# A change to a kernel

A Trainium2 kernel in raw Bass. Each change is traced through the code before it is run; then its result is given, and at the end why.

## The inputs

From the reference program:

~~~python
kernel_name = 'mk_gnn_ffn_d1_gnn_r8_48fb08'
~~~

The reference program's inputs, by name, type and shape:

~~~text
x: float32 [12500, 256]
src: int32 [200000]
dst: int32 [200000]
L0_gnn_Wl: float32 [256, 256]
L0_gnn_bl: float32 [256]
L0_gnn_Wr: float32 [256, 256]
L0_gnn_br: float32 [256]
L0_gnn_att: float32 [8, 32]
L0_gnn_bias: float32 [256]
L0_gnn_gamma: float32 [256]
L0_gnn_beta: float32 [256]
L0_ffn_W1: float32 [256, 1024]
L0_ffn_b1: float32 [1024]
L0_ffn_Wg: float32 [1024, 8]
L0_ffn_bg: float32 [8]
L0_ffn_Wd: float32 [8, 1024, 256]
L0_ffn_bd: float32 [8, 256]
~~~

## The kernel

This version passes the check below. Parts that the changes do not touch are left out, as marked.

~~~python
from contextlib import ExitStack
import concourse.bass as bass
from concourse import mybir
P = 128
F32 = mybir.dt.float32
F32R = mybir.dt.float32r
BF16 = mybir.dt.bfloat16
I32 = mybir.dt.int32
ALU = mybir.AluOpType
ACT = mybir.ActivationFunctionType
AX = mybir.AxisListType
EPS = 1e-5
NEG = -1e30
NODES, EDGES, D = 12500, 200000, 256
HEADS, HD = 8, 32
HS = HD + 1
C = 12
BLOCK = P * C
RING = 3
# ... lines 20 to 25 left out
SW = HEADS * HS + HEADS
XW = D + HEADS
def setup(nc, src, dst, src_pad, dst_pad, xr_d, st_d, rows_d, tabf_d, tabi_d):
    with ExitStack() as ctx:
        sb = lambda n, s, d=F32: ctx.enter_context(nc.sbuf_tensor(n, s, d))
        sem = lambda n: ctx.enter_context(nc.semaphore(n))
# ... lines 32 to 87 left out
            def then(ins):
                n[0] += 1
                ins.then_inc(v, 1)
                dve.wait_ge(v, n[0])
# ... lines 92 to 120 left out
def edges(nc, att, xl_d, xr_d, src_pad, dst_pad, st_d, tabf_d, tabi_d):
    with ExitStack() as ctx:
        sb = lambda n, s, d=F32: ctx.enter_context(nc.sbuf_tensor(n, s, d))
        ps = lambda n, s, d=F32: ctx.enter_context(nc.psum_tensor(n, s, d))
        sem = lambda n: ctx.enter_context(nc.semaphore(n))
# ... lines 126 to 145 left out
        consts = sem("consts2"); cz = sem("cz2"); oz = sem("oz"); attin = sem("attin")
# ... lines 147 to 165 left out
        def _(sp):
# ... lines 167 to 174 left out
            W = tab[0:1, 0, :]
# ... lines 176 to 202 left out
                def slot(k, r, u, a, b, c, ahead_idx=True, ahead_win=True):
                    if ahead_idx:
                        sp.wait_ge(xl_in[r], 16 * C * (u + 1))
                        settle()
                        load_idx(k + 3, r, extra)
                    if ahead_win:
                        q = (r + 2) % RING
                        if not (isinstance(k, int) and k == k0):
                            sp.wait_ge(xrp_made, k)
                            sp.wait_ge(rel_made, 2 * k)
                            settle()
                        load_window(k + 2, q, extra)
                    if c:
                        q = (r + 1) % RING
                        sp.wait_ge(new_made, k - 1)
                        settle()
                        sp.dma_start(st_d[rows(window(k - 2)), :], new[:, q, :]).then_inc(stored[q], 16)
                        sp.wait_ge(stored[q], 16 * (u + 1 if r >= 2 else u))
                        settle()
                    if b:
                        q = (r + 2) % RING
                        if not (isinstance(k, int) and k - 1 == k0):
                            pass
                        load_state(k - 1, q) if not (isinstance(k, int) and k - 1 == k0) else None
# ... lines 227 to 424 left out
        def _(pe):
# ... lines 426 to 435 left out
            def slot(k, r, u, a, b, c, ahead=True):
# ... lines 437 to 453 left out
                def scores(k, g, half):
                    if half == 0:
                        pe.wait_ge(s_made, 6 * k + 2 * g + 2)
                    for c_ in range(2 * half, 2 * half + 2):
                        j = 4 * g + c_
                        for h in range(2):
                            last = pe.matmul(ps_e[:, HEADS * j:HEADS * j + HEADS], s[:, h, P * j:P * j + P], att_sb[:, h, :], start=h == 0, stop=h == 1)
                    if half == 1:
                        last.then_inc(e_made, 1)
                def sums(j0, j1):
                    for j in range(j0, j1):
                        last = pe.matmul(psa[:, 0:HEADS * HS], hot[:, qc, j, :].bitcast(F32), px[:, qc, j, :, :].rearrange("p h f -> p (h f)"), start=j == 0, stop=j == C - 1)
# ... lines 466 to 497 left out
                if b:
                    pe.wait_ge(rl_made, k)
                    for j in range(C):
                        last = pe.matmul(ps_v[:, j, :, :], hot[:, qb, j, :], rh[:, j, :, :], start=True, stop=True)
# ... lines 502 to 507 left out
                if b:
                    pe.wait_ge(ml_made, k)
                    for j in range(C):
                        last = pe.matmul(ps_m[:, j, :, :], hotTb[:, qb, P * j:P * j + P], mh[:], start=True, stop=True)
# ... lines 512 to 525 left out
def project(nc, x, Wl, Wr, bl, br, att, xn_d, xl_d, xr_d):
    T = 4
    ROWS = T * P
    GROUPS = -(-NODES // ROWS)
    with ExitStack() as ctx:
        sb = lambda n, s, d=F32: ctx.enter_context(nc.sbuf_tensor(n, s, d))
        ps = lambda n, s, d=F32: ctx.enter_context(nc.psum_tensor(n, s, d))
        sem = lambda n: ctx.enter_context(nc.semaphore(n))
        xb = sb("xb", [P, 2, T, D]); xnb = sb("xnb", [P, 2, T, D]); xT = sb("xT", [P, 2, 2, ROWS])
        W = sb("W", [P, 2, 2 * D]); bias = sb("bias", [P, 2, D]); att_row = sb("att_row", [P, 2, D]); att_02 = sb("att_02", [P, 2, D])
        lr = sb("lr", [P, 2, T, 2, XW]); weighted = sb("weighted", [P, T, 2, D])
        stats = sb("stats", [P, T, 6]); mv = sb("mv", [P, 2, T, 2]); ve = sb("ve", [P, 2, T]); half = sb("half", [P, T]); rstd = sb("rstd", [P, 2, T])
        ident = sb("ident", [P, P]); ones = sb("ones", [P, P])
        psT = ps("psT", [P, 2, 2, 512]); psY = ps("psY", [P, T, 512])
        consts = sem("consts"); cones = sem("cones"); wload = sem("wload"); att_made = sem("att_made")
# ... lines 541 to 575 left out
            def slot(g, b, u):
                if not is_last(g, 1):
                    normed(g + 1, 1 - b, u + b)
                sp.wait_ge(lr_made, g + 1)
                if is_last(g, 1):
                    sp.wait_ge(lr_out[1 - b], 32 * u)
                sp.dma_start(rows(xl_d, g), lr[:, b, :, 0, :]).then_inc(lr_out[b], 16)
                sp.dma_start(rows(xr_d, g), lr[:, b, :, 1, :]).then_inc(lr_out[b], 16)
# ... lines 584 to 601 left out
            def slot(g, b, u):
                for q in range(T):
                    if q == 3 and not is_last(g, 2):
                        inverse_deviation(g + 2, b)
                    pool.wait_ge(biased, T * g + q + 1)
                    if not (isinstance(g, int) and g == 0):
                        pool.wait_ge(lr_made, g)
                    pool.tensor_tensor(weighted[:, q, :, :], lr[:, b, q, :, 0:D], att_02[:], ALU.mult).then_inc(weighted_made, 1)
            groups(pool, slot)
        @block.vector
        def _(dve):
            def statistics(g, b, u):
# ... lines 614 to 622 left out
                for q in range(T):
                    last = dve.bn_aggr(mv[:, b, q, :], stats[:, q, :])
# ... lines 625 to 627 left out
            def normalise(g, b, u):
# ... lines 629 to 632 left out
                for q in range(T):
                    last = dve.tensor_scalar(xnb[:, b, q, :], xb[:, b, q, :], mv[:, b, q, 0:1], rstd[:, b, q:q + 1], ALU.subtract, ALU.mult)
# ... lines 635 to 646 left out
            def slot(g, b, u):
                if not (isinstance(g, int) and g < 2):
                    dve.wait_ge(lr_out[b], 32 * u)
                add_bias(g, b, 0)
                if not is_last(g, 1):
                    normalise(g + 1, 1 - b, u + b)
                add_bias(g, b, 1)
                head_sums(g, b, 0)
                add_bias(g, b, 2)
                if not is_last(g, 2):
                    statistics(g + 2, b, u + 1)
                add_bias(g, b, 3)
                head_sums(g, b, 1)
                head_sums(g, b, 2)
                head_sums(g, b, 3).then_inc(lr_made, 1)
            groups(dve, slot)
        @block.scalar
        def _(act):
            def copy_turned(g, b):
                act.wait_ge(turned, g + 1)
                if not (isinstance(g, int) and g < 2):
                    act.wait_ge(y_made, T * (g - 1))
                for h in range(2):
                    act.copy(xT[:, b, h, :], psT[:, b, h, :]).then_inc(xT_made, 1)
            copy_turned(0, 0)
            def slot(g, b, u):
                if not is_last(g, 1):
                    copy_turned(g + 1, 1 - b)
            groups(act, slot)
        @block.tensor
        def _(pe):
            pe.wait_ge(consts, 2)
            def turn(g, b):
                pe.wait_ge(xn_made, g + 1)
                if not (isinstance(g, int) and g < 2):
                    pe.wait_ge(xT_made, 2 * (g - 1))
                for q in range(T):
                    for h in range(2):
                        last = pe.transpose(psT[:, b, h, P * q:P * q + P], xnb[:, b, q, P * h:P * h + P], ident[:])
                last.then_inc(turned, 1)
            turn(0, 0)
            pe.wait_ge(wload, 8 * 16)
            def slot(g, b, u):
                pe.wait_ge(xT_made, 2 * (g + 1))
                for q in range(T):
                    if q == 2 and not is_last(g, 1):
                        turn(g + 1, 1 - b)
                    if not (isinstance(g, int) and g == 0):
                        pe.wait_ge(biased, T * (g - 1) + q + 1)
                    for h in range(2):
                        last = pe.matmul(psY[:, q, :], xT[:, b, h, P * q:P * q + P], W[:, h, :], start=h == 0, stop=h == 1)
                    last.then_inc(y_made, 1)
            groups(pe, slot)
HID, EXPERTS = 1024, 8
HC = HID // P
T4 = 4
GROUP = T4 * P
GROUPS = -(-NODES // GROUP)
LAST0 = NODES - GROUP
REPEATED = (GROUPS - 1) * GROUP - LAST0
CAP = (NODES // P + 2) * P
RW = D + 4
ETILES = (NODES + EXPERTS * (P - 1)) // P
ROUTED = EXPERTS * CAP + P
NOWHERE = float(1 << 20)
def nodes(nc, x, bias, gamma, beta, W1, b1, Wg, bg, xn_d, st_d, routed_d, etab_d):
    with ExitStack() as ctx:
# ... lines 714 to 742 stand in the diff
            r0 = rows(g)
            return a[bass.ds(r0, GROUP), :].rearrange("(t p) c -> p t c", p=P)
        @block.sync
        def _(sp):
            rb = lambda a, n: a.rearrange("(o c) -> o c", o=1).to_broadcast([P, n])
            sp.dma_start(bias_r[:], rb(bias, D)).then_inc(wload, 16)
            sp.dma_start(gamma_r[:], rb(gamma, D)).then_inc(wload, 16)
            sp.dma_start(beta_r[:], rb(beta, D)).then_inc(wload, 16)
            sp.dma_start(bg_r[:], rb(bg, EXPERTS)).then_inc(wload, 16)
            sp.dma_start(w1[:], W1.rearrange("(k p) c -> p k c", p=P)).then_inc(wload, 16)
            sp.dma_start(wg[:], Wg.rearrange("(k p) c -> p k c", p=P)).then_inc(wload, 16)
            with nc.allow_non_contiguous_dma(reason="bias by hidden unit"):
                sp.dma_start(b1c[:], b1.rearrange("(k p) -> p k", p=P)).then_inc(wload, 16)
            def load(g, b):
# ... lines 757 to 773 stand in the diff
                sp.dma_start(etab_d[1, :, None], eti[0:ETILES, 1:2]).then_inc(tstored, 16)
            sp.dma_start(routed_d[EXPERTS * CAP:ROUTED, :], pad[:]).then_inc(tstored, 16)
            sp.wait_ge(tstored, 48)
        @block.gpsimd
        def _(pool):
            pool.memset(ones[:], 1.0).then_inc(cz, 1)
            pool.memset(half[:], -0.5).then_inc(consts, 1)
            pool.memset(valid[:], 1.0).then_inc(cz, 1)
            pool.iota(pid[:], [[0, 1]], base=0, channel_multiplier=1, allow_small_or_imprecise_dtypes=True).then_inc(consts, 1)
            pool.iota(nodei[:], [[P, T4]], base=0, channel_multiplier=1, allow_small_or_imprecise_dtypes=True).then_inc(consts, 1)
            pool.iota(cap0[:], [[CAP, EXPERTS]], base=0, channel_multiplier=0, allow_small_or_imprecise_dtypes=True).then_inc(consts, 1)
            pool.iota(prio[:], [[-1, EXPERTS]], base=EXPERTS, channel_multiplier=0, allow_small_or_imprecise_dtypes=True).then_inc(consts, 1)
            pool.iota(j128[:], [[0, 1]], base=0, channel_multiplier=P, allow_small_or_imprecise_dtypes=True).then_inc(consts, 1)
            pool.wait_ge(cz, 2)
            pool.affine_select(out=ident[:], in_=ones[:], compare_op=ALU.is_equal, fill=0.0, base=0, pattern=[[-1, P]], channel_multiplier=1).then_inc(consts, 1)
            pool.affine_select(out=tri[:], in_=ones[:], compare_op=ALU.is_gt, fill=0.0, base=0, pattern=[[1, P]], channel_multiplier=-1).then_inc(consts, 1)
            pool.affine_select(out=valid[:], in_=ones[:, 0:T4], compare_op=ALU.is_ge, fill=0.0, base=-REPEATED, pattern=[[P, T4]], channel_multiplier=1).then_inc(consts, 1)
            def rsqrt(g, n):
                pool.wait_ge(vp, 2 * g + n + 1)
                pool.tensor_tensor(rstd[:], ve[:], half[:], ALU.pow).then_inc(rst, 1)
            def scatter(g, b):
                pool.wait_ge(pos_done, g + 1)
                pool.sem_inc(dpassed, 1)
# ... lines 797 to 813 stand in the diff
            pool.wait_ge(padded, 16 * EXPERTS)
        @block.vector
        def _(dve):
            dve.memset(cnt[:], 0.0)
            dve.memset(before[:, 0, :], 0.0)
            dve.memset(pad[:, 0:RW - 1], 0.0)
            dve.memset(pad[:, RW - 1:RW], NOWHERE)
            dve.wait_ge(consts, 9)
            dve.wait_ge(wload, 7 * 16)
            dve.tensor_scalar(invalid[:], valid[:], -NOWHERE, NOWHERE, ALU.mult, ALU.add)
            N_STEPS, R_STEPS = [None], [None]
            def chain(s, g, total):
                n = [0]
                def then(ins, wait=True):
                    n[0] += 1
                    ins.then_inc(s, 1)
# ... lines 830 to 888 stand in the diff
                then(dve.tensor_reduce(lmax[:], ex[:], AX.X, ALU.add))
                then(dve.reciprocal(lmax[:], lmax[:]))
                then(dve.tensor_tensor(pr[:], ex[:], e3(lmax[:]), ALU.mult))
                dve.tensor_reduce(top[:], pr[:], AX.X, ALU.max).then_inc(top_done, 1)
                dve.wait_ge(top_done, g + 1)
                dve.tensor_copy(row[:, b, :, D + 2], top[:])
                dve.tensor_scalar(row[:, b, :, D + 3], nodei[:], rowbase[:, 0:1], None, ALU.add)
                then(dve.tensor_tensor(one[:], pr[:], e3(top[:]), ALU.is_equal))
                then(dve.tensor_tensor(one[:], one[:], prio[:].unsqueeze(1).to_broadcast([P, T4, EXPERTS]), ALU.mult))
                then(dve.tensor_reduce(top[:], one[:], AX.X, ALU.max))
                then(dve.tensor_tensor(one[:], prio[:].unsqueeze(1).to_broadcast([P, T4, EXPERTS]), e3(top[:]), ALU.is_equal))
                if last:
                    dve.tensor_tensor(one[:], one[:], e3(valid[:]), ALU.mult).then_inc(masked, 1)
                    dve.wait_ge(masked, 1)
# ... lines 903 to 909 stand in the diff
                dve.tensor_tensor(rk[:], rk[:], one[:], ALU.mult).then_inc(rk_s, 1)
                dve.tensor_tensor(cnt[:], cnt[:], psr[:, T4, :], ALU.add)
                dve.wait_ge(rk_s, 2 * g + 2)
                dve.tensor_reduce(posf[:], rk[:], AX.X, ALU.add).then_inc(pf_done, 1)
                dve.tensor_scalar(rowbase[:], rowbase[:], float(GROUP), None, ALU.add)
                dve.wait_ge(pf_done, g + 1)
                if last:
# ... lines 917 to 939 stand in the diff
                ins.then_inc(tstep, 1)
                dve.wait_ge(tstep, q[0])
            then(dve.tensor_scalar(nti[:], cnt[:], float(P - 1), None, ALU.add))
            then(dve.tensor_scalar(nti[:], nti[:], 7, None, ALU.arith_shift_right))
            then(dve.tensor_copy(ntf[:], nti[:]))
            then(dve.memset(w[:, 0, :], 1.0))
            then(dve.tensor_tensor_scan(w[:, 1, :], w[:, 0, :], ntf[:], 0.0, ALU.mult, ALU.add))
            then(dve.tensor_tensor(w[:, 2, :], w[:, 1, :], ntf[:], ALU.subtract))
            then(dve.tensor_scalar(w[:, 3, :], w[:, 1, :], pid[:, 0:1], None, ALU.is_gt))
            then(dve.tensor_scalar(w[:, 4, :], w[:, 2, :], pid[:, 0:1], None, ALU.is_le))
            then(dve.tensor_tensor(w[:, 3, :], w[:, 3, :], w[:, 4, :], ALU.mult))
            then(dve.tensor_scalar(w[:, 4, :], w[:, 2, :], -float(P), j128[:, 0:1], ALU.mult, ALU.add))
            then(dve.tensor_tensor(w[:, 4, :], w[:, 4, :], cap0[:], ALU.add))
            then(dve.tensor_tensor(w[:, 4, :], w[:, 4, :], w[:, 3, :], ALU.mult))
            then(dve.tensor_scalar(w[:, 5, :], prio[:], -1.0, float(EXPERTS), ALU.mult, ALU.add))
            then(dve.tensor_tensor(w[:, 5, :], w[:, 5, :], w[:, 3, :], ALU.mult))
            then(dve.tensor_reduce(red[:, 0:1], w[:, 3, :], AX.X, ALU.add))
            then(dve.tensor_reduce(red[:, 1:2], w[:, 4, :], AX.X, ALU.add))
            then(dve.tensor_reduce(et[:, 1:2], w[:, 5, :], AX.X, ALU.add))
            then(dve.tensor_scalar(red[:, 2:3], red[:, 0:1], -float(EXPERTS * CAP), float(EXPERTS * CAP), ALU.mult, ALU.add))
            then(dve.tensor_tensor(et[:, 0:1], red[:, 1:2], red[:, 2:3], ALU.add))
            then(dve.tensor_copy(eti[:], et[:]))
            then(dve.tensor_tensor(w[:, 0, :], cnt[:], cap0[:], ALU.add))
            then(dve.tensor_scalar(padpos[:], w[:, 0, :], pid[:, 0:1], None, ALU.add))
            dve.tensor_copy(red[:, 3:4], red[:, 0:1]).then_inc(tabs, 1)
        @block.scalar
        def _(act):
            act.wait_ge(wload, 7 * 16)
            def elu(g):
                act.wait_ge(neg_done, g + 1)
                act.activation(eneg[:], neg[:], ACT.Exp).then_inc(eneg_done, 1)
# ... lines 971 to 1020 stand in the diff
        ps = lambda n, s, d=F32: ctx.enter_context(nc.psum_tensor(n, s, d))
        sem = lambda n: ctx.enter_context(nc.semaphore(n))
        ring = lambda n: [sem(f"{n}{r}") for r in range(RING)]
        wd = sb("wd", [P, EXPERTS, HC, D]); bdr = sb("bdr", [P, EXPERTS, D]); w1 = sb("x_w1", [P, 2, HID]); b1c = sb("x_b1c", [P, HC])
        row = sb("x_row", [P, RING, RW]); x2 = sb("x_x2", [P, D]); x2T = sb("x_x2T", [P, RING, 2, P]); H = sb("x_H", [P, RING, HC, P])
        y = sb("x_y", [P, RING, D]); res = sb("x_res", [P, RING, D]); node = sb("x_node", [P, RING, 1], I32)
        ident = sb("x_ident", [P, P]); ones = sb("x_ones", [P, P]); tab = sb("x_tab", [1, 2, ETILES], I32)
        psx = ps("x_psx", [P, 2, 256]); psh = ps("x_psh", [P, 2, 512]); psy = ps("x_psy", [P, 3, 512])
        cz = sem("x_cz"); consts = sem("x_consts"); wload = sem("x_wload"); row_in = ring("row_in"); x2_done = sem("x_x2_done"); xT = sem("x_xT"); xT_copied = sem("x_xT_copied")
        h_made = sem("x_h_made"); gelu = sem("x_gelu"); y_made = sem("x_y_made"); y1 = sem("x_y1"); res_done = sem("x_res"); stored = ring("x_stored"); passed = sem("x_passed")
        block = ctx.enter_context(nc.Block())
        one = lambda t: slice(t, t + 1) if isinstance(t, int) else bass.ds(t, 1)
        def slots(eng, slot):
            slot(0, 0, 0, down=False)
            slot(1, 1, 0)
            slot(2, 2, 0)
            with eng.Fori(1, ETILES // RING - 1) as i:
                for r in range(RING):
                    slot(RING * i + r, r, i)
            for t in range(ETILES - RING, ETILES):
                slot(t, t % RING, t // RING, turn=t + 1 < ETILES)
            slot(ETILES, 0, ETILES // RING, up=False, turn=False)
# ... lines 1043 to 1049 left out
        def _(sp):
            sp.dma_start(tab[:], etab_d[None, :, :]).then_inc(wload, 16)
            sp.dma_start(w1[:], W1.rearrange("(k p) c -> p k c", p=P)).then_inc(wload, 16)
            with nc.allow_non_contiguous_dma(reason="bias by hidden unit"):
                sp.dma_start(b1c[:], b1.rearrange("(k p) -> p k", p=P)).then_inc(wload, 16)
            sp.dma_start(bdr[:], bd.rearrange("(o e) d -> o e d", o=1).to_broadcast([P, EXPERTS, D])).then_inc(wload, 16)
            for e in range(EXPERTS):
                sp.dma_start(wd[:, e, :, :], Wd[e, :, :].rearrange("(k p) c -> p k c", p=P)).then_inc(wload, 16)
            sp.wait_ge(wload, 16 * 12)
            def step(t, r, u):
                first = sp.value_load(tab[0:1, 0, one(t)], min_val=0, max_val=ROUTED - P)
                if not (isinstance(u, int) and u == 0):
                    sp.wait_ge(res_done, t - 2)
                    sp.sem_inc(passed, 1)
                sp.dma_start(row[:, r, :], routed_d[bass.ds(first, P), :]).then_inc(row_in[r], 16)
            run(sp, step)
        @block.gpsimd
        def _(pool):
# ... lines 1068 to 1070 left out
            def step(t, r, u):
                pool.wait_ge(res_done, t + 1)
                pool.sem_inc(passed, 1)
                pool.indirect_dma_start(out[:, :], bass.IndirectOffsetOnAxis(node[:, r, :], 0), res[:, r, :], None, bounds_check=NODES - 1, oob_is_err=False).then_inc(stored[r], 16)
# ... lines 1075 to 1097 left out
            def slot(t, r, u, up=True, turn=True, down=True):
                if turn:
                    normal(t + 1, (r + 1) % RING, u + 1 if r == 2 else u)
                if down:
                    finish(t - 1, (r + 2) % RING, u - 1 if r == 0 else u)
            slots(dve, slot)
        @block.scalar
        def _(act):
            act.wait_ge(wload, 16 * 12)
            def copy_turned(t, r):
                act.wait_ge(xT, t + 1)
                act.copy(x2T[:, r, :, :], psx[:, :, 0:P]).then_inc(xT_copied, 1)
            copy_turned(0, 0)
            def slot(t, r, u, up=True, turn=True, down=True):
                if up:
                    for half in range(2):
                        act.wait_ge(h_made, 2 * t + half + 1)
                        for c in range(HC // 2):
                            last = act.activation(H[:, r, HC // 2 * half + c, :], psh[:, half, P * c:P * c + P], ACT.Gelu, bias=b1c[:, HC // 2 * half + c:HC // 2 * half + c + 1])
                        last.then_inc(gelu, 1)
                if turn:
                    copy_turned(t + 1, (r + 1) % RING)
            slots(act, slot)
        @block.tensor
        def _(pe):
            pe.wait_ge(wload, 16 * 12)
            pe.wait_ge(consts, 1)
            def project_down(t, r, e, c0, c1):
# ... lines 1126 to 1130 left out
                for c in range(c0, c1):
                    last = pe.matmul(psy[:, r, 0:D], H[:, r, c, :], wd[:, bass.ds(e, 1), c, :].rearrange("p o d -> p (o d)"), start=c == 0, stop=c == HC - 1)
                if c1 == HC:
                    last.then_inc(y_made, 1)
            def turn_rows(t, r):
# ... lines 1136 to 1138 left out
                for h in range(2):
                    last = pe.transpose(psx[:, h, 0:P], x2[:, P * h:P * h + P], ident[:])
                last.then_inc(xT, 1)
            def hidden(t, r, half):
                if not (isinstance(t, int) and t == 0):
                    pe.wait_ge(gelu, 2 * t + half - 1)
                for c in range(HC // 2):
                    for h in range(2):
                        at = P * (HC // 2 * half + c)
                        last = pe.matmul(psh[:, half, P * c:P * c + P], w1[:, h, at:at + P], x2T[:, r, h, :], start=h == 0, stop=h == 1)
                last.then_inc(h_made, 1)
            turn_rows(0, 0)
            def slot(t, r, u, up=True, turn=True, down=True):
                if down:
                    e = pe.value_load(tab[0:1, 1, one(t - 1)], min_val=0, max_val=EXPERTS - 1)
                if up:
                    pe.wait_ge(xT_copied, t + 1)
                    hidden(t, r, 0)
                    hidden(t, r, 1)
                if down:
                    project_down(t - 1, (r + 2) % RING, e, 0, HC // 2)
                if turn:
                    turn_rows(t + 1, (r + 1) % RING)
                if down:
                    project_down(t - 1, (r + 2) % RING, e, HC // 2, HC)
# ... lines 1164 to 1199 left out
~~~

## The check

Each version is built for the chip and then run in the instruction-level simulator with its race detector on. The run must end, and the outputs must be finite and agree with the reference within bounds. A version can fail by a data race, a semaphore race, a deadlock, NaN or inf, wrong values, a read of memory that it has not written, or a refusal by the build. The simulator fills memory that was never written with NaN and refuses most reads of bytes that still belong to an earlier tile.

## Change 1, to the kernel above

~~~diff
--- before.py
+++ after.py
@@ -714,29 +714,42 @@
         sb = lambda n, s, d=F32: ctx.enter_context(nc.sbuf_tensor(n, s, d))
         ps = lambda n, s, d=F32: ctx.enter_context(nc.psum_tensor(n, s, d))
         sem = lambda n: ctx.enter_context(nc.semaphore(n))
-        stb = sb("n_st", [P, 2, T4, SW]); xnb = sb("n_xn", [P, 2, T4, D]); xb = sb("n_x", [P, 2, T4, D])
-        rden = sb("rden", [P, T4, HEADS]); z = sb("z", [P, T4, D]); neg = sb("neg", [P, T4, D]); eneg = sb("eneg", [P, T4, D])
+        stb = sb("n_st", [P, RING, T4, SW]); xnb = sb("n_xn", [P, RING, T4, D]); xb = sb("n_x", [P, RING, T4, D]); znorm = sb("znorm", [P, T4, D]); scaled = sb("scaled", [P, T4, D])
+        rden = sb("rden", [P, T4, HEADS]); z = sb("z", [P, T4, D]); y = sb("n_y", [P, T4, D]); neg = sb("neg", [P, T4, D]); eneg = sb("eneg", [P, T4, D])
         stats = sb("n_stats", [P, T4, 6]); mv = sb("n_mv", [P, T4, 2]); ve = sb("n_ve", [P, T4]); rstd = sb("n_rstd", [P, T4])
-        row = sb("row", [P, 2, T4, RW]); x2n = sb("x2n", [P, T4, D]); x2T = sb("x2T", [P, 2, GROUP]); H = sb("H", [P, HC, GROUP])
+        row = sb("row", [P, RING, T4, RW]); x2n = sb("x2n", [P, T4, D]); x2T = sb("x2T", [P, 2, GROUP]); H = sb("H", [P, HC, GROUP])
         bias_r = sb("bias_r", [P, D]); gamma_r = sb("gamma_r", [P, D]); beta_r = sb("beta_r", [P, D]); bg_r = sb("bg_r", [P, EXPERTS])
         w1 = sb("w1", [P, 2, HID]); b1c = sb("b1c", [P, HC]); wg = sb("wg", [P, HC, EXPERTS])
         lg = sb("lg", [P, T4, EXPERTS]); lmax = sb("lmax", [P, T4]); ex = sb("ex", [P, T4, EXPERTS]); pr = sb("pr", [P, T4, EXPERTS])
         one = sb("one_hot", [P, T4, EXPERTS]); before = sb("before", [P, T4 + 1, EXPERTS]); cnt = sb("cnt", [P, EXPERTS]); cap0 = sb("cap0", [P, EXPERTS])
-        prio = sb("prio", [P, EXPERTS]); top = sb("top", [P, T4]); rk = sb("rk", [P, T4, EXPERTS]); posf = sb("posf", [P, T4]); posi = sb("posi", [P, 2, T4], I32)
+        prio = sb("prio", [P, EXPERTS]); top = sb("top", [P, T4]); rk = sb("rk", [P, T4, EXPERTS]); posf = sb("posf", [P, T4]); posi = sb("posi", [P, RING, T4], I32)
         valid = sb("valid", [P, T4]); invalid = sb("invalid", [P, T4]); half = sb("n_half", [P, T4]); ident = sb("n_ident", [P, P]); ones = sb("n_ones", [P, P]); tri = sb("tri", [P, P])
         pid = sb("pid", [P, 1]); nodei = sb("nodei", [P, T4])
         j128 = sb("n_j128", [P, 1]); nti = sb("nti", [P, EXPERTS], I32); ntf = sb("ntf", [P, EXPERTS]); w = sb("n_w", [P, 6, EXPERTS]); red = sb("n_red", [P, 4]); et = sb("et", [P, 2]); eti = sb("eti", [P, 2], I32)
         pad = sb("pad", [P, RW]); padpos = sb("padpos", [P, EXPERTS], I32)
-        psx = ps("psx", [P, 2, GROUP]); psh = ps("psh", [P, 2, GROUP]); psl_ = ps("psl", [P, 512]); psr_ = ps("psr", [P, 512])
+        psx = ps("psx", [P, 2, GROUP]); psh = ps("psh", [P, 4, GROUP]); psl_ = ps("psl", [P, 512]); psr_ = ps("psr", [P, 512])
         psl = psl_[:, 0:T4 * EXPERTS].rearrange("p (t e) -> p t e", e=EXPERTS); psr = psr_[:, 0:(T4 + 1) * EXPERTS].rearrange("p (t e) -> p t e", e=EXPERTS)
-        cz = sem("n_cz"); consts = sem("n_consts"); wload = sem("n_wload"); loaded = [sem("n_loaded0"), sem("n_loaded1")]
+        cz = sem("n_cz"); consts = sem("n_consts"); wload = sem("n_wload"); loaded = [sem(f"n_loaded{q}") for q in range(RING)]; xnb_done = sem("xnb_done"); zn_done = sem("zn_done"); scaled_done = sem("scaled_done"); shifted = sem("shifted")
         x1_done = sem("x1_done"); z_done = sem("z_done"); vp = sem("n_vp"); rst = sem("n_rst"); neg_done = sem("neg_done"); eneg_done = sem("eneg_done"); x2_done = sem("x2_done")
-        xT = sem("n_xT"); xT_copied = sem("xT_copied"); h_made = sem("h_made"); gelu_done = sem("gelu_done"); l_made = sem("l_made"); lm_done = sem("lm_done"); ex_done = sem("ex_done")
-        hot_done = sem("n_hot_done"); r_made = sem("r_made"); pos_done = sem("pos_done"); scattered = [sem("scattered0"), sem("scattered1")]; passed = sem("n_passed"); dpassed = sem("n_dpassed")
+        xT = sem("n_xT"); xT_copied = sem("xT_copied"); h_made = sem("h_made"); gelu_done = sem("gelu_done"); l_part = sem("l_part"); lm_done = sem("lm_done"); ex_done = sem("ex_done")
+        hot_done = sem("n_hot_done"); r_made = sem("r_made"); pos_done = sem("pos_done"); scattered = [sem(f"scattered{q}") for q in range(RING)]; passed = sem("n_passed"); dpassed = sem("n_dpassed")
         rowbase = sb("rowbase", [P, 1]); dpassed2 = sem("n_dpassed2"); top_done = sem("top_done"); masked = sem("masked"); masked2 = sem("masked2"); rk_s = sem("rk_step"); pf_done = sem("pf_done")
-        link_s = sem("node_step"); route_s = sem("route_step"); tabs = sem("n_tabs"); padded = sem("padded"); tstep = sem("tstep"); tstored = sem("tstored")
+        link_s = sem("node_step"); lg_done = sem("lg_done"); route_s = sem("route_step"); tabs = sem("n_tabs"); padded = sem("padded"); tstep = sem("tstep"); tstored = sem("tstored")
         block = ctx.enter_context(nc.Block())
         bro = lambda v, s: v.to_broadcast(s)
+        def slots(eng, first, slot):
+            first()
+            for g in range(RING):
+                slot(g, g, 0, route=g >= 1)
+            with eng.Fori(1, (GROUPS - 1) // RING) as i:
+                for b in range(RING):
+                    slot(RING * i + b, b, i)
+            slot(GROUPS - 1, (GROUPS - 1) % RING, (GROUPS - 1) // RING, ahead=False)
+            slot(GROUPS, GROUPS % RING, GROUPS // RING, hidden=False, ahead=False)
+        def after(b, u):
+            return ((b + 1) % RING, u + 1 if b == RING - 1 else u)
+        def previous(b, u):
+            return ((b - 1) % RING, u - 1 if b == 0 else u)
         def rows(g):
             return LAST0 if isinstance(g, int) and g == GROUPS - 1 else g * GROUP
         def grouped(a, g):
@@ -757,17 +770,16 @@
                 sp.dma_start(stb[:, b, :, :], grouped(st_d, g)).then_inc(loaded[b], 16)
                 sp.dma_start(xnb[:, b, :, :], grouped(xn_d, g)).then_inc(loaded[b], 16)
                 sp.dma_start(xb[:, b, :, :], grouped(x, g)).then_inc(loaded[b], 16)
-            load(0, 0)
-            load(1, 1)
-            with sp.Fori(0, (GROUPS - 3) // 2) as i:
-                for b in range(2):
-                    g = 2 * i + b
+            for g in range(RING):
+                load(g, g)
+            with sp.Fori(0, (GROUPS - 4) // RING) as i:
+                for b in range(RING):
+                    g = RING * i + b
                     sp.wait_ge(x1_done, g + 1)
                     sp.sem_inc(passed, 1)
-                    load(g + 2, b)
-            for g in range((GROUPS - 3) // 2 * 2, GROUPS - 2):
-                sp.wait_ge(x1_done, g + 1)
-                load(g + 2, g % 2)
+                    load(g + RING, b)
+            sp.wait_ge(x1_done, GROUPS - RING)
+            load(GROUPS - 1, (GROUPS - 1) % RING)
             sp.wait_ge(tabs, 1)
             with nc.allow_non_contiguous_dma(reason="a table row"):
                 sp.dma_start(etab_d[0, :, None], eti[0:ETILES, 0:1]).then_inc(tstored, 16)
@@ -797,17 +809,33 @@
                 for t in range(T4):
                     pool.indirect_dma_start(routed_d[:, :], bass.IndirectOffsetOnAxis(posi[:, b, t:t + 1], 0), row[:, b, t, :], None,
                                             bounds_check=ROUTED - 1, oob_is_err=False).then_inc(scattered[b], 16)
-            rsqrt(0, 0)
-            rsqrt(0, 1)
-            with pool.Fori(0, (GROUPS - 1) // 2) as i:
-                for b in range(2):
-                    rsqrt(2 * i + b + 1, 0)
-                    rsqrt(2 * i + b + 1, 1)
-                    scatter(2 * i + b, b)
-            scatter(GROUPS - 1, 0)
+            def add_node_bias(g, b, u):
+                pool.wait_ge(loaded[b], 48 * (u + 1))
+                pool.tensor_tensor(xnb[:, b, :, :], xnb[:, b, :, :], bias_r[:].unsqueeze(1).to_broadcast([P, T4, D]), ALU.add).then_inc(xnb_done, 1)
+            def scale_shift(g):
+                pool.wait_ge(zn_done, g + 1)
+                pool.tensor_tensor(scaled[:], znorm[:], gamma_r[:].unsqueeze(1).to_broadcast([P, T4, D]), ALU.mult).then_inc(scaled_done, 1)
+                pool.wait_ge(scaled_done, g + 1)
+                pool.tensor_tensor(z[:], scaled[:], beta_r[:].unsqueeze(1).to_broadcast([P, T4, D]), ALU.add).then_inc(shifted, 1)
+            def first():
+                pool.wait_ge(wload, 7 * 16)
+                add_node_bias(0, 0, 0)
+                rsqrt(0, 0)
+                scale_shift(0)
+                rsqrt(0, 1)
+            def slot(g, b, u, hidden=True, ahead=True, route=True):
+                if ahead:
+                    add_node_bias(g + 1, *after(b, u))
+                    rsqrt(g + 1, 0)
+                    scale_shift(g + 1)
+                if route:
+                    scatter(g - 1, previous(b, u)[0])
+                if ahead:
+                    rsqrt(g + 1, 1)
+            slots(pool, first, slot)
             pool.wait_ge(tabs, 1)
-            pool.wait_ge(scattered[0], 16 * T4 * ((GROUPS + 1) // 2))
-            pool.wait_ge(scattered[1], 16 * T4 * (GROUPS // 2))
+            for q in range(RING):
+                pool.wait_ge(scattered[q], 16 * T4 * len(range(q, GROUPS, RING)))
             for e in range(EXPERTS):
                 pool.indirect_dma_start(routed_d[:, :], bass.IndirectOffsetOnAxis(padpos[:, e:e + 1], 0), pad[:, :], None,
                                         bounds_check=ROUTED - 1, oob_is_err=False).then_inc(padded, 16)
@@ -830,59 +858,65 @@
                     if wait:
                         dve.wait_ge(s, total * g + n[0])
                 return then, n
-            NT = 11
-            def node(g, b, u):
+            def lg_step(g):
+                dve.wait_ge(l_part, HC * (g + 1))
+                dve.tensor_tensor(lg[:], psl, bg_r[:].unsqueeze(1).to_broadcast([P, T4, EXPERTS]), ALU.add).then_inc(lg_done, 1)
+            def moments(g, src, k):
+                for t in range(T4):
+                    ins = dve.bn_stats(stats[:, t, :], src[:, t, :])
+                ins.then_inc(z_done, 1)
+                dve.wait_ge(z_done, 4 * g + 2 * k + 1)
+                dve.sem_inc(dpassed2, 1)
+                for t in range(T4):
+                    ins = dve.bn_aggr(mv[:, t, :], stats[:, t, :])
+                ins.then_inc(z_done, 1)
+                dve.wait_ge(z_done, 4 * g + 2 * k + 2)
+                dve.tensor_scalar(ve[:], mv[:, :, 1], EPS, None, ALU.add).then_inc(vp, 1)
+            NT = 7
+            def node_start(g, b, u, logits):
                 then, n = chain(link_s, g, NT)
                 heads = lambda v: v.rearrange("p t (h f) -> p t h f", f=HS)
                 acc = heads(stb[:, b, :, 0:HEADS * HS])
-                f3 = lambda v: v.unsqueeze(1).to_broadcast([P, T4, D])
                 dve.wait_ge(loaded[b], 48 * (u + 1))
                 then(dve.tensor_scalar(rden[:], acc[:, :, :, HD], 0.0, None, ALU.is_equal))
                 then(dve.tensor_tensor(rden[:], rden[:], acc[:, :, :, HD], ALU.add))
                 then(dve.reciprocal(rden[:], rden[:]))
-                then(dve.tensor_tensor(z[:].rearrange("p t (h f) -> p t h f", f=HD), acc[:, :, :, 0:HD], rden[:].unsqueeze(3).to_broadcast([P, T4, HEADS, HD]), ALU.mult))
-                then(dve.tensor_tensor(z[:], z[:], f3(bias_r[:]), ALU.add))
-                then(dve.tensor_tensor(z[:], z[:], xnb[:, b, :, :], ALU.add))
-                def moments(src, k):
-                    for t in range(T4):
-                        ins = dve.bn_stats(stats[:, t, :], src[:, t, :])
-                    ins.then_inc(z_done, 1)
-                    dve.wait_ge(z_done, 4 * g + 2 * k + 1)
-                    dve.sem_inc(dpassed2, 1)
-                    for t in range(T4):
-                        ins = dve.bn_aggr(mv[:, t, :], stats[:, t, :])
-                    ins.then_inc(z_done, 1)
-                    dve.wait_ge(z_done, 4 * g + 2 * k + 2)
-                    dve.tensor_scalar(ve[:], mv[:, :, 1], EPS, None, ALU.add).then_inc(vp, 1)
-                    dve.wait_ge(rst, 2 * g + k + 1)
-                moments(z, 0)
+                then(dve.tensor_tensor(y[:].rearrange("p t (h f) -> p t h f", f=HD), acc[:, :, :, 0:HD], rden[:].unsqueeze(3).to_broadcast([P, T4, HEADS, HD]), ALU.mult))
+                dve.wait_ge(xnb_done, g + 1)
+                then(dve.tensor_tensor(y[:], y[:], xnb[:, b, :, :], ALU.add))
+                if logits:
+                    lg_step(g - 2)
+                moments(g, y, 0)
+                dve.wait_ge(rst, 2 * g + 1)
                 for t in range(T4):
-                    ins = dve.tensor_scalar(z[:, t, :], z[:, t, :], mv[:, t, 0:1], rstd[:, t:t + 1], ALU.subtract, ALU.mult)
-                then(ins)
-                then(dve.tensor_tensor(z[:], z[:], f3(gamma_r[:]), ALU.mult))
-                then(dve.tensor_tensor(z[:], z[:], f3(beta_r[:]), ALU.add))
+                    ins = dve.tensor_scalar(znorm[:, t, :], y[:, t, :], mv[:, t, 0:1], rstd[:, t:t + 1], ALU.subtract, ALU.mult)
+                ins.then_inc(zn_done, 1)
+            def node_middle(g, b, u):
+                dve.wait_ge(shifted, g + 1)
                 dve.tensor_scalar(neg[:], z[:], 0.0, None, ALU.min).then_inc(neg_done, 1)
                 if not (isinstance(u, int) and u == 0):
                     dve.wait_ge(scattered[b], 16 * T4 * u)
-                then(dve.scalar_tensor_tensor(out=row[:, b, :, 0:D], in0=z[:], scalar=0.0, in1=xb[:, b, :, :], op0=ALU.max, op1=ALU.add))
+                dve.scalar_tensor_tensor(out=row[:, b, :, 0:D], in0=z[:], scalar=0.0, in1=xb[:, b, :, :], op0=ALU.max, op1=ALU.add).then_inc(link_s, 1)
+            def node_end(g, b, u):
+                dve.wait_ge(link_s, NT * g + 6)
                 dve.wait_ge(eneg_done, g + 1)
                 dve.scalar_tensor_tensor(out=row[:, b, :, 0:D], in0=eneg[:], scalar=-1.0, in1=row[:, b, :, 0:D], op0=ALU.add, op1=ALU.add).then_inc(x1_done, 1)
                 dve.wait_ge(x1_done, g + 1)
-                moments(row[:, b, :, 0:D], 1)
+                moments(g, row[:, b, :, 0:D], 1)
+                dve.wait_ge(rst, 2 * g + 2)
                 dve.tensor_copy(row[:, b, :, D], mv[:, :, 0])
-                then(dve.tensor_copy(row[:, b, :, D + 1], rstd[:]))
+                dve.tensor_copy(row[:, b, :, D + 1], rstd[:]).then_inc(link_s, 1)
+                dve.wait_ge(link_s, NT * g + 7)
                 if not (isinstance(g, int) and g == 0):
                     dve.wait_ge(xT, g)
                 for t in range(T4):
                     ins = dve.tensor_scalar(x2n[:, t, :], row[:, b, t, 0:D], mv[:, t, 0:1], rstd[:, t:t + 1], ALU.subtract, ALU.mult)
                 ins.then_inc(x2_done, 1)
-                assert n[0] == NT, n
-            RT = 10
-            def route(g, b, last=False):
+            RT = 9
+            def choose(g, b, last=False):
                 then, n = chain(route_s, g, RT)
                 e3 = lambda v: v.unsqueeze(2).to_broadcast([P, T4, EXPERTS])
-                dve.wait_ge(l_made, g + 1)
-                then(dve.tensor_tensor(lg[:], psl, bg_r[:].unsqueeze(1).to_broadcast([P, T4, EXPERTS]), ALU.add))
+                dve.wait_ge(lg_done, g + 1)
                 then(dve.tensor_reduce(lmax[:], lg[:], AX.X, ALU.max))
                 dve.tensor_tensor(lg[:], lg[:], e3(lmax[:]), ALU.subtract).then_inc(lm_done, 1)
                 dve.wait_ge(ex_done, g + 1)
@@ -903,7 +937,10 @@
                 for t in range(T4):
                     dve.tensor_tensor(before[:, t + 1, :], before[:, t, :], one[:, t, :], ALU.add).then_inc(hot_done, 1)
                     dve.wait_ge(hot_done, 4 * g + t + 1)
+                assert n[0] == RT - 1, n
+            def place(g, b, last=False):
                 dve.wait_ge(r_made, g + 1)
+                then = lambda ins: (ins.then_inc(route_s, 1), dve.wait_ge(route_s, RT * (g + 1)))
                 then(dve.tensor_tensor(rk[:], psr[:, 0:T4, :], cnt[:].unsqueeze(1).to_broadcast([P, T4, EXPERTS]), ALU.add))
                 dve.tensor_tensor(rk[:], rk[:], cap0[:].unsqueeze(1).to_broadcast([P, T4, EXPERTS]), ALU.add).then_inc(rk_s, 1)
                 dve.wait_ge(rk_s, 2 * g + 1)
@@ -917,23 +954,32 @@
                     dve.tensor_tensor(posf[:], posf[:], invalid[:], ALU.add).then_inc(masked, 1)
                     dve.wait_ge(masked, 2)
                 dve.tensor_copy(posi[:, b, :], posf[:]).then_inc(pos_done, 1)
-                assert n[0] == RT, n
             dve.memset(rowbase[:], 0.0)
-            node(0, 0, 0)
-            node(1, 1, 0)
-            route(0, 0)
-            with dve.Fori(1, (GROUPS - 1) // 2) as i:
-                node(2 * i, 0, i)
-                route(2 * i - 1, 1)
-                node(2 * i + 1, 1, i)
-                route(2 * i, 0)
-            k = (GROUPS - 1) // 2
-            node(2 * k, 0, k)
-            route(2 * k - 1, 1)
-            dve.wait_ge(pos_done, GROUPS - 1)
-            dve.memset(rowbase[:], float(LAST0)).then_inc(masked2, 1)
-            dve.wait_ge(masked2, 1)
-            route(2 * k, 0, last=True)
+            def first():
+                node_start(0, 0, 0, False)
+                node_middle(0, 0, 0)
+                node_end(0, 0, 0)
+            def slot(g, b, u, hidden=True, ahead=True, route=True):
+                nb, nu = after(b, u)
+                pb = previous(b, u)[0]
+                last = isinstance(g, int) and g == GROUPS
+                if last:
+                    dve.wait_ge(pos_done, GROUPS - 1)
+                    dve.memset(rowbase[:], float(LAST0)).then_inc(masked2, 1)
+                    dve.wait_ge(masked2, 1)
+                if ahead:
+                    node_start(g + 1, nb, nu, route)
+                elif route:
+                    lg_step(g - 1)
+                if route:
+                    choose(g - 1, pb, last)
+                if ahead:
+                    node_middle(g + 1, nb, nu)
+                if route:
+                    place(g - 1, pb, last)
+                if ahead:
+                    node_end(g + 1, nb, nu)
+            slots(dve, first, slot)
             q = [0]
             def then(ins):
                 q[0] += 1
@@ -971,50 +1017,85 @@
             def softmax(g):
                 act.wait_ge(lm_done, g + 1)
                 act.activation(ex[:], lg[:], ACT.Exp).then_inc(ex_done, 1)
-            def hidden(g):
+            def copy_turned(g):
                 act.wait_ge(xT, g + 1)
+                if not (isinstance(g, int) and g == 0):
+                    act.wait_ge(h_made, HC * g)
                 act.copy(x2T[:], psx[:]).then_inc(xT_copied, 1)
-                for c in range(HC):
-                    act.wait_ge(h_made, HC * g + c + 1)
-                    act.activation(H[:, c, :], psh[:, c % 2, :], ACT.Gelu, bias=b1c[:, c:c + 1]).then_inc(gelu_done, 1)
-            elu(0)
-            with act.Fori(0, (GROUPS - 1) // 2) as i:
-                for b in range(2):
-                    hidden(2 * i + b)
-                    elu(2 * i + b + 1)
-                    softmax(2 * i + b)
-            hidden(GROUPS - 1)
-            softmax(GROUPS - 1)
+            def gelu(g, c):
+                act.wait_ge(h_made, HC * g + c + 1)
+                if not (isinstance(g, int) and g == 0):
+                    act.wait_ge(l_part, HC * (g - 1) + c + 1)
+                act.activation(H[:, c, :], psh[:, c % 4, :], ACT.Gelu, bias=b1c[:, c:c + 1]).then_inc(gelu_done, 1)
+            def first():
+                elu(0)
+                copy_turned(0)
+            def slot(g, b, u, hidden=True, ahead=True, route=True):
+                if hidden:
+                    gelu(g, 0)
+                    gelu(g, 1)
+                if route:
+                    softmax(g - 1)
+                if hidden:
+                    for c in range(2, 5):
+                        gelu(g, c)
+                if ahead:
+                    elu(g + 1)
+                if hidden:
+                    for c in range(5, HC):
+                        gelu(g, c)
+                if ahead:
+                    copy_turned(g + 1)
+            slots(act, first, slot)
         @block.tensor
         def _(pe):
             pe.wait_ge(consts, 9)
             pe.wait_ge(wload, 7 * 16)
-            def step(g):
+            def turn(g):
                 pe.wait_ge(x2_done, g + 1)
+                if not (isinstance(g, int) and g == 0):
+                    pe.wait_ge(xT_copied, g)
                 for h in range(2):
                     for t in range(T4):
                         last = pe.transpose(psx[:, h, P * t:P * t + P], x2n[:, t, P * h:P * h + P], ident[:])
                 last.then_inc(xT, 1)
-                pe.wait_ge(xT_copied, g + 1)
-                for c in range(HC):
-                    if not (isinstance(g, int) and g == 0 and c < 2):
-                        pe.wait_ge(gelu_done, HC * g + c - 1)
-                    pe.matmul(psh[:, c % 2, :], w1[:, 0, P * c:P * c + P], x2T[:, 0, :], start=True, stop=False)
-                    pe.matmul(psh[:, c % 2, :], w1[:, 1, P * c:P * c + P], x2T[:, 1, :], start=False, stop=True).then_inc(h_made, 1)
-                pe.wait_ge(gelu_done, HC * g + HC)
+            def up(g, c):
+                if not (isinstance(g, int) and g == 0 and c < 4):
+                    pe.wait_ge(gelu_done, HC * g + c - 3)
+                pe.matmul(psh[:, c % 4, :], w1[:, 0, P * c:P * c + P], x2T[:, 0, :], start=True, stop=False)
+                pe.matmul(psh[:, c % 4, :], w1[:, 1, P * c:P * c + P], x2T[:, 1, :], start=False, stop=True).then_inc(h_made, 1)
+            def logits(g, c):
+                pe.wait_ge(gelu_done, HC * g + c + 1)
+                if c == 0 and not (isinstance(g, int) and g == 0):
+                    pe.wait_ge(lg_done, g)
                 for t in range(T4):
-                    for c in range(HC):
-                        last = pe.matmul(psl[:, t, :], H[:, c, P * t:P * t + P], wg[:, c, :], start=c == 0, stop=c == HC - 1)
-                last.then_inc(l_made, 1)
+                    last = pe.matmul(psl[:, t, :], H[:, c, P * t:P * t + P], wg[:, c, :], start=c == 0 and t == 0, stop=c == HC - 1, skip_group_check=True)
+                last.then_inc(l_part, 1)
+            def ranks(g):
                 pe.wait_ge(hot_done, 4 * g + 4)
+                if not (isinstance(g, int) and g == 0):
+                    pe.wait_ge(pos_done, g)
                 flat = lambda v: v.rearrange("p t e -> p (t e)")
                 pe.matmul(flat(psr[:, 0:T4, :]), tri[:], flat(one[:]), start=True, stop=False, skip_group_check=True)
                 pe.matmul(flat(psr[:, 0:T4, :]), ones[:], flat(before[:, 0:T4, :]), start=False, stop=True, skip_group_check=True)
                 pe.matmul(psr[:, T4, :], ones[:], before[:, T4, :], start=True, stop=True, skip_group_check=True).then_inc(r_made, 1)
-            step(0)
-            with pe.Fori(0, (GROUPS - 1) // 2) as i:
-                step(2 * i + 1)
-                step(2 * i + 2)
+            def slot(g, b, u, hidden=True, ahead=True, route=True):
+                if hidden:
+                    pe.wait_ge(xT_copied, g + 1)
+                    up(g, 0)
+                    for c in range(1, 5):
+                        up(g, c)
+                        logits(g, c - 1)
+                if route:
+                    ranks(g - 1)
+                if hidden:
+                    for c in range(5, HC):
+                        up(g, c)
+                        if c == HC - 1 and ahead:
+                            turn(g + 1)
+                        logits(g, c - 1)
+                    logits(g, HC - 1)
+            slots(pe, lambda: turn(0), slot)
 def experts(nc, W1, b1, Wd, bd, routed_d, etab_d, out):
     with ExitStack() as ctx:
         sb = lambda n, s, d=F32: ctx.enter_context(nc.sbuf_tensor(n, s, d))
~~~

### Trace

1. Hunks in order.
 - Allocations: `stb`, `xnb`, `xb`, `row`, `posi`, `loaded`, `scattered` go from 2 to 3 slots. `znorm`, `scaled`, `y` are new. `psh` goes from 2 to 4 banks. `l_part` replaces `l_made`; `lg_done`, `xnb_done`, `zn_done`, `scaled_done`, `shifted` are new; `slots`, `after`, `previous` are added.
 - Sync: load ring of 3.
 - Pool: bias add, scale and shift move here; scatter lags by one.
 - Vector: `node` becomes start/middle/end; `route` becomes `lg_step`/`choose`/`place`.
 - Scalar and tensor: gelu, hidden and logits are interleaved per chunk.

2. Trips. GROUPS = ceil(12500/512) = 25. `slots` runs g = 0, 1, 2; `Fori(1, 8)` gives i = 1..7, so g = 3..23; then 24 (b=0, u=8) and 25 (b=1, u=8). The bound is exclusive, as the removed `Fori(0, (GROUPS - 1) // 2)` with its separate last group shows. Slot 2 ahead: `after(2,0)` = (0,1), group 3. Slot 25: `previous` gives 0 = 24 % 3. Each group is started, hidden and routed once.

3. Space. PSUM: psx 2 + psh 4 + psl 1 + psr 1 = 8 banks, exactly the eight available. SBUF: stb 13056, xnb and xb 12288 each, row 12480, H 16384, w1 8192, eight 4096-byte buffers and small ones come to about 116 KiB, far below the limit.

4. Loads. Loads 0..2, then i = 0..6 loads groups 3..23 after `x1_done >= g+1`; the last waits for 22 and loads 24 into slot 0, last used by 21. Can a load overwrite `xnb` while Pool adds into it? `x1_done` for g follows the vector wait `xnb_done, g + 1`, and that follows Pool's wait on `loaded`. The same chain keeps the next 48 increments off a pending wait. `xb` is read before `link_s` NT*g+6, which `node_end` awaits before x1_done.

5. Pool's scale and shift. `znorm` is written by four `tensor_scalar`, the last with `zn_done`; Pool waits, writes `scaled`, waits `scaled_done`, writes `z`. Could `znorm` for g+1 be written while Pool reads g? `node_middle(g)` waits `shifted >= g+1` first. Could `z` be overwritten while Vector reads it? Its readers are `neg` and the `scalar_tensor_tensor`; `node_end` waits for the latter's `link_s`, and zn_done for the next group comes later. Pool's operands are all SBUF; gamma, beta and bias sit behind `pool.wait_ge(wload, 7 * 16)`.

6. `rstd`, `ve`. Pool's order is rsqrt(g+1,0), scale_shift, scatter(g-1), rsqrt(g+1,1): vp counts 2g+3 and 2g+4. `ve` is rewritten only after the rst wait at 2g+1 or 2g+2. `rstd` k=0 is read before zn_done, and Pool has passed that wait before rsqrt(.,1). Reads of k=1 by x2n precede the next vp in the vector FIFO, with several completed chain waits between.

7. Counts. `link_s`: five steps in start, 6 in middle, 7 in end; NT = 7. `route_s`: choose has lmax, sum, reciprocal, pr, four more on one/top: 8 = RT-1; place adds the ninth and waits 9(g+1). z_done: 4g+1..4g+4. `masked` is 1 in choose and 2 in place, last group only.

8. `row`, `posi`. `node_middle(3)` waits `scattered[0] >= 64`, from scatter(0), which Pool issues in slot 1 after pos_done 1; `node_middle(3)` is in vector slot 2. The later D+2 and D+3 columns and `posi` belong to the same slot, already freed by that wait. Final waits: 9, 8, 8 scatters times 64; they match g % 3.

9. Route state. choose(g-1), node_middle(g+1), place(g-1): does anything between overwrite `one`, `before` or `cnt`? The middle touches `neg` and `row` only. The next choose follows place, which waited r_made, so PE has finished with `one` and `before`. `rowbase` is read by choose(g-1) after g-1 additions; for the last group slot 25 waits pos_done 24 and sets LAST0.

10. Logits accumulation. `start=c == 0 and t == 0`: at c=0, t=1..3 have no start. Do they add onto the last group's sums? The Trainium skill's PSUM page says a first matmul clears the written bits of the whole 2 KiB bank over the written quadrants. The t=0 output covers all 128 partitions of the bank `psl_`, so t=1..3 find clear bits and overwrite; c=1..7 accumulate. One start per bank per group is the idiom that page gives. The columns 8t..8t+7 are disjoint.

11. `psl` and `lg`. `lg_step(g-1)` waits l_part 8g; logits(g,0) waits lg_done g. No collision. `lg` is rewritten only after the earlier choose waited ex_done, so softmax has read it.

12. PE and scalar buffers. up(g,c) waits gelu_done 8g+c-3, the gelu four chunks back, so bank c%4 is free; g=0, c<4 is exempt. gelu(g,c) waits l_part 8(g-1)+c+1, the last reader of H[c]. copy_turned(g+1) waits h_made 8(g+1), so x2T is no longer in use; turn waits xT_copied. ranks waits pos_done, so `psr` has been read.

13. Deadlock, slot g in the middle. PE: up0, up1, logits0 (needs lg_done g). Vector gives that in node_start(g+1), needing l_part 8g from slot g-1 and Pool's bias add, whose load needs x1_done g-1. Scalar: gelu0, gelu1, softmax(g-1) after lm_done; gelu2..4; elu(g+1) needs node_middle(g+1), which needs choose(g-1) and Pool's shift, and nothing from ranks. PE then does ranks on hot_done 4g; place, node_end, x2_done g+2; turn(g+1); logits6, 7. Scalar's gelu5..7 need only ups after ranks. copy_turned(g+1) comes after turn. Pool's scatter waits place(g-1), before node_end's vp. No cycle. Slot 0 skips route on every engine alike; slots 24 and 25 skip ahead alike.

14. Rewritten tails: `neg` waits on the earlier `eneg_done`, and `eneg` is rewritten after x1_done was awaited. `cnt` at the end is read after pf_done, signalled by a later vector instruction than its add. Whether any new buffer or semaphore name repeats one in the omitted lines is not visible.

15. Weighing. No race, cycle or wrong count was found. The riskiest new access is the chunk-wise accumulation of four groups in `psl`, closed by the single start at c=0, t=0 together with `pe.wait_ge(lg_done, g)`. The forecast is that the version will pass.

Verdict before the run: it passes the check (chance of passing: 85 in 100).

### Result

The version passed the check.

## Why change 1 passed

A near version failed with a data race:

~~~text
PsumBankConflict: PSUM bank conflict (core 0): DVE READ(psl) and the earlier PE WRITE(psl) both use PSUM bank 6, partitions 0-31, and nothing orders them: the earlier instruction is PE instruction #15116 and engine DVE is only synchronized with PE instructions through #15100.
Prior Instruction I-9569 :  PE Matmult out=[dt.float32@psl_set+24:[[512, 128], [1, 8]]] in=[dt.float32@wg_set+56:[[64, 128], [1, 8]], dt.float32@H_set+3968:[[4096, 128], [1, 128]]] start_tensor_calc=False stop_tensor_calc=True tile_size=(128, 128) tile_position=(0, 0)  update:S[l_part]++1
[cut]
~~~

From that version to this one (the hunks that bear on the fault; 2 others are left out):

~~~diff
--- before.py
+++ after.py
@@ -732,5 +732,5 @@
         cz = sem("n_cz"); consts = sem("n_consts"); wload = sem("n_wload"); loaded = [sem(f"n_loaded{q}") for q in range(RING)]; xnb_done = sem("xnb_done"); zn_done = sem("zn_done"); scaled_done = sem("scaled_done"); shifted = sem("shifted")
         x1_done = sem("x1_done"); z_done = sem("z_done"); vp = sem("n_vp"); rst = sem("n_rst"); neg_done = sem("neg_done"); eneg_done = sem("eneg_done"); x2_done = sem("x2_done")
-        xT = sem("n_xT"); xT_copied = sem("xT_copied"); h_made = sem("h_made"); gelu_done = sem("gelu_done"); l_made = sem("l_made"); l_part = sem("l_part"); lm_done = sem("lm_done"); ex_done = sem("ex_done")
+        xT = sem("n_xT"); xT_copied = sem("xT_copied"); h_made = sem("h_made"); gelu_done = sem("gelu_done"); l_part = sem("l_part"); lm_done = sem("lm_done"); ex_done = sem("ex_done")
         hot_done = sem("n_hot_done"); r_made = sem("r_made"); pos_done = sem("pos_done"); scattered = [sem(f"scattered{q}") for q in range(RING)]; passed = sem("n_passed"); dpassed = sem("n_dpassed")
         rowbase = sb("rowbase", [P, 1]); dpassed2 = sem("n_dpassed2"); top_done = sem("top_done"); masked = sem("masked"); masked2 = sem("masked2"); rk_s = sem("rk_step"); pf_done = sem("pf_done")
@@ -862,5 +860,5 @@
                 return then, n
             def lg_step(g):
-                dve.wait_ge(l_made, g + 1)
+                dve.wait_ge(l_part, HC * (g + 1))
                 dve.tensor_tensor(lg[:], psl, bg_r[:].unsqueeze(1).to_broadcast([P, T4, EXPERTS]), ALU.add).then_inc(lg_done, 1)
             def moments(g, src, k):
@@ -1074,6 +1072,4 @@
                     last = pe.matmul(psl[:, t, :], H[:, c, P * t:P * t + P], wg[:, c, :], start=c == 0 and t == 0, stop=c == HC - 1, skip_group_check=True)
                 last.then_inc(l_part, 1)
-                if c == HC - 1:
-                    pe.sem_inc(l_made, 1)
             def ranks(g):
                 pe.wait_ge(hot_done, 4 * g + 4)
~~~

The easiest break is Vector's read of `psl` in `lg_step` while PE finishes the last logits matmul. This version keeps it right with `dve.wait_ge(l_part, HC * (g + 1))`: `last.then_inc(l_part, 1)` sits on the matmul itself, eight per group. The other direction, the next group's first write, is held by `pe.wait_ge(lg_done, g)`.

The near version waited on `l_made`, raised by a separate `pe.sem_inc(l_made, 1)` after the chunk's matmuls. The Trainium skill's PSUM page decides it: a sequencer-only semaphore operation waits for dispatch of earlier engine instructions, not completion, while an increment attached to an engine instruction fires when that completes.

The message names the pair. The PE write is at `psl_set+24`, with `wg_set+56` and `H_set+3968`, which is t=3, c=7, the group's final matmul, in bank 6 (psx 0-1, psh 2-5). DVE is synchronized only through PE #15100, while the write is #15116. That matmul already carried `S[l_part]++1`; the vector wait simply did not use it. The page counts such a same-bank overlap as a hardware error. Neither version was run on a chip (not run).

The trace in hindsight. The forecast was right. Step 11 decided it with "`lg_step(g-1)` waits l_part 8g", but it did not say that this increment rides on the matmul, and step 15 named `pe.wait_ge(lg_done, g)` instead, which guards the opposite direction.

Step 3, "about 116 KiB": the buffers sum to 115100 bytes, about 112 KiB. Step 13, "gelu5..7 need only ups": they also wait for `l_part` 8g-2, 8g-1 and 8g, met in slot g-1, so the absence of a cycle stands.

Step 14 left possible name clashes in unprinted lines open; the pass settles that for the build.

To carry over. When a PSUM reader's wait is rewritten, check that the semaphore is incremented by the last producing matmul itself or a later one, and not by a separate `sem_inc` queued after it with neither a wait for that matmul nor an explicit drain between, and that the awaited count includes that increment.
